# A change to a kernel

A Trainium2 kernel in raw Bass. Each change is traced through the code before it is run; then its result is given, and at the end why.

## The inputs

The reference program's inputs, by name, type and shape:

~~~text
x: float32 [3125, 128]
src: int32 [100000]
dst: int32 [100000]
edge_type_8: int32 [100000]
L0_gnn_W1: float32 [128, 128]
L0_gnn_b1: float32 [128]
L0_gnn_g1: float32 [128]
L0_gnn_beta1: float32 [128]
L0_gnn_W2: float32 [128, 128]
L0_gnn_b2: float32 [128]
L0_gnn_g2: float32 [128]
L0_gnn_beta2: float32 [128]
L0_gnn_W3: float32 [128, 128]
L0_gnn_b3: float32 [128]
L0_gnn_g3: float32 [128]
L0_gnn_beta3: float32 [128]
L1_gnn_W: float32 [128, 128]
L1_gnn_b: float32 [128]
L2_gnn_eps: float32 [1]
L2_gnn_W1: float32 [128, 128]
L2_gnn_b1: float32 [128]
L2_gnn_g1: float32 [128]
L2_gnn_beta1: float32 [128]
L2_gnn_W2: float32 [128, 128]
L2_gnn_b2: float32 [128]
L2_gnn_g2: float32 [128]
L2_gnn_beta2: float32 [128]
L3_gnn_W1: float32 [8, 128, 256]
L3_gnn_root1: float32 [128, 256]
L3_gnn_b1: float32 [256]
L3_gnn_W2: float32 [8, 256, 128]
L3_gnn_root2: float32 [256, 128]
L3_gnn_b2: float32 [128]
~~~

## The kernel

This version passes the check below. Parts that the changes do not touch are left out, as marked.

~~~python
from contextlib import ExitStack
import concourse.bass as bass
from concourse import mybir
ALU = mybir.AluOpType
ACT = mybir.ActivationFunctionType
AX = mybir.AxisListType
F32 = mybir.dt.float32
F16 = mybir.dt.float16
I32 = mybir.dt.int32
U32 = mybir.dt.uint32
P = 128
EPS = 1e-5
REL = 8
WA, WA_LOG2 = 16, 4
WR, WR_LOG2 = 64, 6
REGS = 32
# ... lines 17 to 23 stand in the diff
class Mark:
    def __init__(self, sem):
        self.sem, self.n = sem, 0
    def up(self, by=1):
        self.n += by
        return self.n
# ... lines 30 to 47 left out
def gnn_stack(nc, io, out):
    N, D = io["x"].shape
    E = io["src"].shape[0]
    NB = -(-N // P)
    NP = NB * P
    FULL = N // P
    TAILN = N - FULL * P
    T = -(-E // P)
    TB = -(-T // P)
    TFULL = (E // P) // P
    TROWS = E // P - TFULL * P
    TREST = E - (E // P) * P
    TLAST = T - TFULL * P
# ... lines 61 to 66 stand in the diff
    NCH = -(-NP // CH)
    chunk = [(c * CH, min(CH, NP - c * CH)) for c in range(NCH)]
    quads = [range(b, min(b + 4, NB)) for b in range(0, NB, 4)]
    NQ = len(quads)
    G = WR * REL // P
    GN = P // REL
    NW4 = NB * P // WR
    WPB = P // WR
    RR = REL + 1
    GB = WPB * G
    ctx = ExitStack()
    with ctx:
        def sem(name):
            return ctx.enter_context(nc.semaphore(name))
        def sb(name, shape, dt, where=None):
            return (where or ctx).enter_context(nc.sbuf_tensor(name, shape, dt))
# ... lines 83 to 88 stand in the diff
        ones_row = sb("ones_row", [1, P], F32)
        xres = sb("xres", [P, NB, D], F32)
        zT = sb("zT", [P, NP], F32)
        znode = zT[:, :].rearrange("p (b d) -> p b d", d=D)
        stats = sb("stats", [P, NB, 6], F32)
        mv = sb("mv", [P, NB, 2], F32)
        rstd = sb("rstd", [P, NB], F32)
        root = sb("root", [P, 2, NB], F32)
        nmr = sb("nmr", [P, NB], F32)
# ... lines 98 to 103 stand in the diff
        scr_c = nc.dram_tensor("scr_code", [P, JR], F32, kind="Internal").ap()
        table1 = nc.dram_tensor("table1", [NP, 2 * D], F16, kind="Internal").ap()
        table2 = nc.dram_tensor("table2", [NP * REL, 2 * D], F16, kind="Internal").ap()
# ... lines 107 to 115 left out
        def carve(shape, dt=F32):
            n = 1
            for k in shape[1:]:
                n *= k
            v = flat[0:shape[0], carved[0]:carved[0] + n]
            carved[0] += n
            shape = list(shape)
            if dt == F16:
                shape[-1] *= 2
            if dt != F32:
                v = v.bitcast(dt)
            if len(shape) == 3:
                v = v.rearrange("p (a b) -> p a b", b=shape[2])
            if len(shape) == 4:
                v = v.rearrange("p (a b c) -> p a b c", b=shape[2], c=shape[3])
            assert carved[0] <= NB * NP // 2
            return v
# ... lines 133 to 142 left out
        steps = carve([P, JA])
        steps16 = carve([P, JA // 2 + 1], F16)
        ends = carve([P, 4, TB])
        span = carve([P, 4, TB])
        tcol = carve([P, TB])
        tmp_i = carve([P, TB], I32)
        v_i = carve([P, 2, TB, P], I32)
        S_LO, S_HI, TYPE, D_LO, D_HI, TILE = 0, 1, 2, (3, 5), (4, 6), 7
        piece = carve([P, 8, TB, P // 2], F16)
        NPICK = 5
        pick = carve([P, 2 * NPICK, CH // 2], F16)
        exp_f = carve([P, 6, CH])
# ... lines 155 to 166 stand in the diff
        NC = NB * WA
        NG_LO = -(-JA // LG)
        own = ExitStack()
        iota = sb("iota", [P, NC], F16, own)
        minus_iota = sb("minus_iota", [P, P], F16, own)
        lo_hot = sb("lo_hot", [P, NLO, LG, P], F16, own)
        hi_hot = sb("hi_hot", [P, NHI, NC], F16, own)
        own.close()
        dense = ExitStack()
        split = sb("split", [P, NB, 2, D], F16, dense)
        hT = split[:, :, :, :].rearrange("p b s d -> p (b s d)").bitcast(F32)
        weights = sb("weights", [P, 7, D], F32, dense)
        deg = sb("deg", [P, NB], F32, dense)
        dinv = sb("dinv", [P, NB], F32, dense)
        W_NAMES = ["L0_gnn_W1", "L0_gnn_W2", "L0_gnn_W3", "L1_gnn_W", "L2_gnn_W1", "L2_gnn_W2"]
        WT = {name: weights[:, k, :] for k, name in enumerate(W_NAMES)}
# ... lines 183 to 198 stand in the diff
        w1_r = w1.rearrange("p (r o) -> p r o", o=H)
        w2_r = w2.rearrange("p (h r d) -> p h r d", r=RR, d=D)
        ones_all = carve([P, P])
        parts = carve([P, 2, REL * 2, D // 2], F16)
        w1p = sb("w1p", [P, 2, RR, H], F16, rel)
# ... lines 204 to 209 stand in the diff
        scales = sb("scales", [P, 2, 4], F32, rel)
        unscale = sb("unscale", [P, 8], F32, rel)
# ... lines 212 to 217 stand in the diff
        root_out = znode
        PRODUCTS = ((1, 0), (0, 1), (0, 0))
        W2C = REL * D
        assert W2C == 2 * CH
        x_in, param_in, prev_in, plan_out, weight_in = (
            sem(n) for n in ("x_in", "param_in", "prev_in", "plan_out", "weight_in"))
        tab_in = [sem(f"tab_in{i}") for i in range(3)]
        list_in, l3_in, table1_out, final_out = (sem(n) for n in ("list_in", "l3_in", "table1_out", "final_out"))
        table2_out = [sem(f"table2_out{i}") for i in range(2)]
        gathered = [sem(f"gathered{i}") for i in range(NG)]
        PARAMS = 16 * (len(ROW_NAMES) + len(COL_NAMES) + HB + 1)
        const_set, cleared, own_dve, own_act, own_pool = (
            sem(n) for n in ("const_set", "cleared", "own_dve", "own_act", "own_pool"))
        ends_set, picked_abs, picked_hot, picked, sums_read, rows_set, planned = (
            sem(n) for n in ("ends_set", "picked_abs", "picked_hot", "picked", "sums_read", "rows_set", "planned"))
        iotas_set, till_set, till_sum, ends_row, words_set, weight_set, gates_set, gate, pad_zero = (
            sem(n) for n in ("iotas_set", "till_set", "till_sum", "ends_row", "words_set", "weight_set", "gates_set", "gate",
                             "pad_zero"))
        low_pool, low_dve, high, crossed, evicted, window_free, selfed = (
            sem(n) for n in ("low_pool", "low_dve", "high", "crossed", "evicted", "window_free", "selfed"))
        turned = [sem(f"turned{t}") for t in range(2)]
        back_act = [sem(f"back_act{t}") for t in range(2)]
        back_dve = [sem(f"back_dve{t}") for t in range(2)]
        counted = [sem(f"counted{t}") for t in range(2)]
        degree_read = [sem(f"degree_read{t}") for t in range(2)]
        var_set, root_set, x_top, x_max = (sem(n) for n in ("var_set", "root_set", "x_top", "x_max"))
        pre_split, split_hi, split_lo, summed, z_act, projected, proj_read, normed, norm_act, norm_dve = (
            sem(n) for n in ("pre_split", "split_hi", "split_lo", "summed", "z_act", "projected", "proj_read",
                             "normed", "norm_act", "norm_dve"))
        w_turned, w_set, eps_set = (sem(n) for n in ("w_turned", "w_set", "eps_set"))
# ... lines 248 to 256 stand in the diff
            sem(n) for n in ("hid_sum", "hid_relu", "hid_high", "hid_low", "tab_sum", "root_sum", "tab_high", "tab_low",
# ... lines 258 to 263 stand in the diff
        NREL = len(PICKS) - NADJ
        SUMS_OF = ({0: [S_LO], 1: [S_HI], 2: [D_LO[0], D_HI[0]], 3: [TILE]},
# ... lines 266 to 308 left out
        def _(e):
# ... lines 310 to 328 left out
            least = e.alloc_register("least_free")
# ... lines 330 to 342 left out
            e.dma_start(index[:, :, :], scr_i).then_inc(list_in, 16)
            e.dma_start(code_r[:, :], scr_c).then_inc(list_in, 16)
            e.dma_start(win[:, :], scr_w).then_inc(list_in, 16)
            e.dma_start(w1_r[:, 0:REL, :], io["L3_gnn_W1"].rearrange("r k o -> k r o")).then_inc(l3_in, 16)
            e.dma_start(w1_r[:, REL, :], io["L3_gnn_root1"]).then_inc(l3_in, 16)
            for h in range(HB):
                e.dma_start(w2_r[:, h, 0:REL, :],
                            io["L3_gnn_W2"][:, h * P:h * P + P, :].rearrange("r k o -> k r o")).then_inc(l3_in, 16)
            e.dma_start(w2_r[:, :, REL, :], io["L3_gnn_root2"].rearrange("(h k) o -> k h o", k=P)).then_inc(l3_in, 16)
            for i, quad in enumerate(quads):
                q0, q1 = quad[0], quad[-1] + 1
# ... lines 354 to 364 stand in the diff
                n_act += sum(final_by_act(b) for b in quad)
                n_dve += sum(not final_by_act(b) for b in quad)
# ... lines 367 to 371 left out
                else:
                    if q0 < FULL:
                        e.dma_start(out[q0 * P:FULL * P, :].rearrange("(b p) d -> p b d", p=P),
                                    xres[:, q0:FULL, :]).then_inc(final_out, 16)
                    e.dma_start(out[FULL * P:N, :], xres[0:TAILN, FULL, :]).then_inc(final_out, 16)
# ... lines 377 to 388 stand in the diff
                    rws = P if b < TFULL else TLAST
                    np_ = c * TB + b
# ... lines 391 to 394 left out
                    for i, kinds in SUMS_OF[k].items():
                        for q in kinds:
                            m = e.matmul(bank[4 * side + i][:, 0:n], piece[0:rws, q, b, :], pick[0:rws, 2 * s + 1, 0:n],
# ... lines 398 to 400 left out
            words = [e.alloc_register(f"banks_of{i}") for i in range(WORDS)]
            e.wait_ge(words_set, 1)
            for j in range(JA):
# ... lines 404 to 413 left out
                word = e.snap(words[w % WORDS], min_val=0, max_val=NWIN ** FIELDS - 1)
# ... lines 415 to 499 left out
            e.transpose(bank[7][:, 0:P], WT["L1_gnn_W"], ident[:, :]).then_inc(w_turned, 1)
# ... lines 501 to 509 left out
            for b in range(NB):
                m = e.transpose(bank[b // 4 % 7][:, b % 4 * P:b % 4 * P + P], cur[:, b * P:b * P + P], ident[:, :])
                if b % 4 == 3 or b == NB - 1:
# ... lines 513 to 530 stand in the diff
            starts = [0, RR, 14, 16, 24]
            bits = {starts[i] + p: (i, p) for i, (_, _, pieces) in enumerate(SQUARES) for p in range(len(pieces))}
            def between(t):
                if t in bits:
                    i, p = bits[t]
                    _, to, pieces = SQUARES[i]
                    if t == 0:
                        e.wait_ge(squared, 4)
                        e.wait_ge(ones_set, 1)
                    if p == 0 and i >= 2:
                        e.wait_ge(bound_set, {2: 2, 3: 1, 4: 3}[i])
                    v = pieces[p]
                    e.matmul(to[:, 0:v.shape[1]], ones_all[:, :], v, start=(p == 0), stop=(p == len(pieces) - 1),
                             skip_group_check=True).then_inc(square_sum, 1)
# ... lines 545 to 588 left out
            e.wait_ge(w_low, RR + HB * RR)
# ... lines 590 to 597 left out
                table_rows(nb)
            e.wait_ge(tab_low, 2 * NB)
# ... lines 600 to 606 stand in the diff
                    e.wait_ge(stats_read, before + 1)
                e.matmul(to, ident[:, :], root_out[:, nb, :], start=True, stop=False, skip_group_check=True)
                for w in range(nb * WPB, (nb + 1) * WPB):
# ... lines 610 to 612 left out
                    for g in slots:
                        m = e.matmul(to, place[:, w % WPB * G, :], sums[:, w, g, 0:D], start=False,
                                     stop=(w % WPB == WPB - 1 and g == 3), skip_group_check=True)
                m.then_inc(placed, 1)
        @block.gpsimd
        def _(e):
            e.memset(ident[:, :], 0.0).then_inc(const_set, 1)
# ... lines 620 to 646 left out
            e.partition_all_reduce(small[:, 7:8], small[:, 6:7], P, bass.bass_isa.ReduceOp.max).then_inc(x_max, 1)
            e.wait_ge(summed, NCH * 5)
# ... lines 649 to 663 stand in the diff
                    s = j % NG
                    if base + j >= NG:
                        e.wait_ge(scattered, base + j - NG + 1 if j >= NG else base)
                    e.indirect_dma_start(
                        gath[:, s, 0:2 * D], None, table,
                        bass.IndirectOffsetOnAxis(ap=index[:, which, j:j + 1].bitcast(U32), axis=0)).then_inc(gathered[s], 16)
            e.wait_ge(list_in, 48)
# ... lines 671 to 679 stand in the diff
            e.wait_ge(inv_set, 2)
            for w in range(NW4):
                e.tensor_scalar(sums[:, w, 2, 0:D], sums[:, w, 2, 0:D], inv[:, w * G + 2:w * G + 3], None,
                                ALU.mult).then_inc(scaled_pool, 1)
        @block.scalar
        def _(e):
            for k, name in enumerate(ROW_NAMES):
                e.dma_start(rows[:, k, :],
                            io[name].rearrange("(a d) -> a d", a=1).broadcast_to([P, D])).then_inc(param_in, 16)
# ... lines 689 to 703 left out
            for c, (k, a0, n) in enumerate(PICKS):
                for b in range(TB):
# ... lines 706 to 708 left out
                    e.activation(pick[:, 2 * (np_ % NPICK), 0:n], steps16[:, a0:a0 + n], ACT.Abs,
                                 bias=span[:, 2 * k, b:b + 1], scale=1.0).then_inc(picked_abs, 1)
            for i in range(NWIN):
# ... lines 712 to 714 left out
                if b == 4:
                    e.wait_ge(sums_read, len(PICKS))
# ... lines 717 to 723 stand in the diff
                k = w % REGS
                if k == 0:
                    n = min(REGS, NWA - w)
                    e.load(end_regs[0:n], end_row[:, w:w + n])
                e.reg_alu(least, end_regs[k], 1, ALU.max)
                e.wait_ge(crossed, least)
                v = bank[(w + 1) % NWIN][:, 0:NC]
                e.activation(adj[:, :, w * WA:(w + 1) * WA], v.rearrange("p (h n) -> p h n", n=WA), ACT.Copy).then_inc(evicted, 1)
                if w < NWA - NWIN:
                    e.wait_ge(evicted, w + 1)
                    e.activation(v, v, ACT.Copy, scale=0.0).then_inc(window_free, 1)
# ... lines 735 to 761 left out
            def normalize(dst, src, quad):
                for b in quad:
                    if b % 2:
                        e.activation(dst[:, b, :], src[:, b, :], ACT.Identity, bias=nmr[:, b:b + 1],
                                     scale=rstd[:, b:b + 1]).then_inc(norm_act, 1)
# ... lines 767 to 821 left out
            for layer in (1, 2):
                for c, (c0, n) in enumerate(chunk):
                    e.wait_ge(mlp_sum, NCH * (layer - 1) + c + 1)
                    e.activation(nxt[:, c0:c0 + n], bank[c][:, 0:n], ACT.Identity, bias=COL[f"L2_gnn_b{layer}"],
                                 scale=1.0).then_inc(mlp_out, 1)
# ... lines 827 to 830 left out
                e.activation(nxt[:, 0:half], nxt[:, 0:half], ACT.Relu, bias=small[:, 8:9],
                             scale=small[:, 6:7]).then_inc(mlp_relu, 1)
                e.activation(nxt[:, half:NP], nxt[:, half:NP], ACT.Relu, bias=small[:, 8:9],
                             scale=small[:, 6:7]).then_inc(mlp_relu, 1)
# ... lines 835 to 837 left out
            for quad in quads:
                normalize(xres, xres, quad)
                dves += sum(b % 2 == 0 for b in quad)
# ... lines 841 to 846 stand in the diff
            e.activation(sqb, colp[:, 8:8 + HB], ACT.Square).then_inc(squared, 1)
# ... lines 848 to 860 stand in the diff
                for h in range(2):
                    v = bank[h][:, :].rearrange("p (r n) -> p r n", n=WR)
                    hi = rowT[:, s, 0, 0:REL, h * WR:(h + 1) * WR]
                    e.wait_ge(row_turned, 2 * nb + h + 1)
                    if h == 0 and nb >= 2:
                        e.wait_ge(hid_sum, nb - 1)
                    e.activation(hi, v, ACT.Copy).then_inc(row_high, 1)
                e.wait_ge(x_turned, nb + 1)
                e.activation(rowT[:, s, 0, REL, :], bank[2][:, 0:P], ACT.Copy, scale=FX).then_inc(x_high, 1)
            def hidden(nb):
# ... lines 871 to 874 left out
                for o in range(HB):
                    e.activation(h32[:, o, :], bank[3][:, o * P:o * P + P], ACT.Relu, bias=unscale[:, 4 + o:5 + o],
                                 scale=unscale[:, 0:1]).then_inc(hid_relu, 1)
# ... lines 878 to 881 left out
            def table_rows(nb):
                s = nb % 2
                for y in range(2):
# ... lines 885 to 888 left out
                    e.activation(rows2[:, :, 0, :], bank[4 + y].rearrange("p (r d) -> p r d", d=D), ACT.Identity,
                                 scale=unscale[:, 2:3]).then_inc(tab_high, 1)
# ... lines 891 to 893 left out
            for nb in range(NB):
                if nb + 1 < NB:
                    hidden(nb + 1)
# ... lines 897 to 902 stand in the diff
                    e.activation(sums[:, w, g, 0:D], sums[:, w, g, 0:D], ACT.Identity,
                                 scale=inv[:, w * G + g:w * G + g + 1]).then_inc(scaled_act, 1)
            def final_rows(b0, b1):
                for b in range(b0, b1):
                    if final_by_act(b):
                        e.activation(xres[:, b, :], final_place(b)[1], ACT.Identity,
                                     bias=nmr[:, b:b + 1], scale=rstd[:, b:b + 1]).then_inc(norm_act, 1)
# ... lines 910 to 916 left out
        def _(e):
# ... lines 918 to 945 left out
            for k, lg, W in ((0, WA_LOG2, WA), (1, WR_LOG2, WR)):
# ... lines 947 to 956 left out
                e.scalar_tensor_tensor(out=v_i[:, 0, :, :], in0=tile3, scalar=float(W), in1=tab_i[:, 1, :, :],
                                       op0=ALU.mult, op1=ALU.add).then_inc(own_dve, 1)
# ... lines 959 to 961 left out
            e.memset(ends[0:1, 1:4:2, 0:1], -1.0).then_inc(own_dve, 1)
            a = own.up()
            e.wait_ge(own_dve, a)
            e.tensor_tensor(span[:, 0:4:2, :], ends[:, 0:4:2, :], ends[:, 1:4:2, :], ALU.add).then_inc(own_dve, 1)
            e.wait_ge(own_dve, own.up())
            e.tensor_scalar(span[:, 0:4:2, :], span[:, 0:4:2, :], -0.5, -0.5, ALU.mult, ALU.add).then_inc(own_dve, 1)
            own.up()
            e.tensor_tensor(span[:, 1:4:2, :], ends[:, 0:4:2, :], ends[:, 1:4:2, :], ALU.subtract).then_inc(own_dve, 1)
            e.wait_ge(own_dve, own.up())
# ... lines 971 to 982 stand in the diff
                W = (WA, WR)[k]
                sets = bank[4 * (c % 2):4 * (c % 2) + 4]
                st = steps[:, a0:a0 + n]
                PLACE, GE, IN, WIN, X, Y = (exp_f[:, i, 0:n] for i in range(6))
                e.wait_ge(picked, TB * (c + 1))
                e.wait_ge(own_dve, own.n)
                e.scalar_tensor_tensor(out=PLACE, in0=st, scalar=-float(W), in1=sets[2][:, 0:n], op0=ALU.mult,
                                       op1=ALU.add).then_inc(own_dve, 1)
                at_place = own.up()
                e.scalar_tensor_tensor(out=WIN, in0=sets[3][:, 0:n], scalar=-1.0, in1=st, op0=ALU.mult,
                                       op1=ALU.add).then_inc(own_dve, 1)
# ... lines 994 to 1091 left out
            e.wait_ge(evicted, NWA)
            e.wait_ge(pad_zero, 1)
# ... lines 1094 to 1100 stand in the diff
                for k, p in enumerate(TURNS[t]):
                    i, j0, n = p["i"], p["j0"], p["n"]
                    if "dve" in (p["a"], p["b"]):
                        e.wait_ge(turned[t], k + 1)
                    if p["a"] == "dve":
                        e.tensor_copy(adj[:, j0:j0 + n, i * P:i * P + P],
                                      flip(bank[p["pa"]].bitcast(F16), n)).then_inc(back_dve[t], 1)
                    if p["b"] == "dve":
                        e.tensor_copy(adj[:, i, j0 * P:(j0 + n) * P],
                                      bank[p["pb"]].bitcast(F16)[:, 0:n * P]).then_inc(back_dve[t], 1)
# ... lines 1111 to 1231 left out
            for layer in (1, 2, 3):
                bias = ROW[f"L0_gnn_b{layer}"]
                scale = small[:, 2 * layer:2 * layer + 1]
# ... lines 1235 to 1301 left out
            for layer in (1, 2):
# ... lines 1303 to 1312 left out
                e.wait_ge(own_dve, own.up())
                e.tensor_tensor(small[:, 7:8], mv[:, 0, 0:1], small[:, 6:7], ALU.mult).then_inc(own_dve, 1)
# ... lines 1315 to 1320 stand in the diff
                e.tensor_tensor(xres[:, b0:b0 + n, :], xres[:, b0:b0 + n, :],
                                bank[i % 7][:, 0:n * P].rearrange("p (b d) -> p b d", d=P), ALU.add).then_inc(own_dve, 1)
# ... lines 1323 to 1327 left out
            for quad in quads:
                normalize(xres, xres, quad)
                e.wait_ge(norm_act, normal_acts.n)
# ... lines 1331 to 1362 stand in the diff
                e.wait_ge(own_dve, own.up())
                e.tensor_scalar(inv[:, :], inv[:, :], factor, None, ALU.mult).then_inc(inv_set, 1)
                e.wait_ge(inv_set, which + 1)
            SUMMED = {}
            total = 0
# ... lines 1368 to 1373 stand in the diff
                    e.tensor_reduce(bound[:, 8:9], bank[6][:, 0:H], AX.X, ALU.add).then_inc(bound_set, 1)
                elif t == 12:
                    e.wait_ge(square_sum, SUMMED["B1"])
                    e.tensor_reduce(bound[:, 1:2], bank[7][:, 0:HB], AX.X, ALU.add).then_inc(bound_set, 1)
                elif t == 13:
                    e.wait_ge(bound_set, 2)
                    e.scalar_tensor_tensor(out=bound[:, 2:3], in0=bound[:, 8:9], scalar=float(RR * D), in1=bound[:, 1:2],
                                           op0=ALU.mult, op1=ALU.add).then_inc(own_dve, 1)
                    own.up()
                elif t in (18, 20):
                    q = (t - 18) // 2
                    e.wait_ge(square_sum, SUMMED[f"w2{q}"])
                    e.tensor_reduce(bound[:, 3 + q:4 + q], bank[7 - q][:, :], AX.X, ALU.max).then_inc(own_dve, 1)
# ... lines 1387 to 1390 left out
                elif t == 26:
                    e.wait_ge(square_sum, SUMMED["R2"])
                    e.tensor_reduce(bound[:, 7:8], bank[7][:, 0:HB * D], AX.X, ALU.add).then_inc(bound_set, 1)
                elif t == 27:
                    e.wait_ge(bound_set, 5)
                    e.tensor_reduce(bound[:, 10:11], bound[:, 5:8], AX.X, ALU.add).then_inc(own_dve, 1)
                    own.up()
                elif t == 28:
                    e.wait_ge(own_dve, own.n)
                    e.tensor_reduce(bound[:, 0:1], bound[:, 3:5], AX.X, ALU.max).then_inc(own_dve, 1)
                    own.up()
                elif t == 29:
                    e.wait_ge(own_dve, own.n)
                    e.tensor_scalar(bound[:, 9:10], bound[:, 2:3], 2.0, None, ALU.mult).then_inc(own_dve, 1)
                    own.up()
# ... lines 1406 to 1413 stand in the diff
                elif t == 33:
                    e.wait_ge(own_dve, own.n)
                    e.tensor_scalar(boundi[:, :], bound[:, 12:16].bitcast(I32), 0x7F800000, None,
                                    ALU.bitwise_and).then_inc(own_dve, 1)
                    own.up()
                elif t == 34:
                    e.wait_ge(own_dve, own.n)
                    e.tensor_scalar(scales[:, 1, :], boundi[:, :].bitcast(F32), 2.0 ** -14, None,
                                    ALU.mult).then_inc(own_dve, 1)
                    own.up()
                elif t == 35:
                    e.wait_ge(own_dve, own.n)
                    e.reciprocal(scales[:, 0, :], scales[:, 1, :]).then_inc(scale_set, 1)
                elif t == 36:
                    e.wait_ge(scale_set, 1)
                    e.scalar_tensor_tensor(out=unscale[:, 0:1], in0=scales[:, 0, 1:2], scalar=1.0 / FX,
                                           in1=scales[:, 1, 0:1], op0=ALU.mult, op1=ALU.mult).then_inc(own_dve, 1)
                    own.up()
                elif t == 37:
                    e.tensor_tensor(unscale[:, 1:2], scales[:, 1, 1:2], scales[:, 1, 2:3], ALU.mult).then_inc(own_dve, 1)
                    own.up()
                elif t == 38:
                    e.wait_ge(own_dve, own.n)
                    e.tensor_tensor(unscale[:, 2:3], unscale[:, 1:2], scales[:, 0, 3:4], ALU.mult).then_inc(own_dve, 1)
                    own.up()
                elif t == 39:
# ... lines 1440 to 1457 stand in the diff
                                inv[:, g0:g0 + GB].unsqueeze(2).broadcast_to([P, GB, D]), ALU.mult).then_inc(row_scaled, 1)
            e.wait_ge(sums_zero, 1)
            e.wait_ge(list_in, 48)
            e.wait_ge(rel_set, 2)
            relation_sums(0, 1.0)
            def turn_rows(nb):
                s = nb % 2
                for h in range(2):
# ... lines 1466 to 1468 left out
                    e.tensor_tensor(lo, v, hi, ALU.subtract).then_inc(row_low, 1)
# ... lines 1470 to 1476 left out
            def table_rows(nb):
# ... lines 1478 to 1485 left out
                e.scalar_tensor_tensor(out=root_out[:, nb, :], in0=bank[6][:, 0:P], scalar=unscale[:, 1:2],
                                       in1=ROW["L3_gnn_b2"], op0=ALU.mult, op1=ALU.add).then_inc(root_read, 1)
# ... lines 1488 to 1492 left out
            for nb in range(NB):
# ... lines 1494 to 1497 left out
                if nb + 3 < NB:
                    scale_rows(nb + 3)
# ... lines 1500 to 1506 stand in the diff
                    if g == 1:
                        e.wait_ge(scaled_act, slots_of(w)[3])
                    else:
                        e.wait_ge(scaled_pool, w + 1)
                    e.scalar_tensor_tensor(out=sums[:, w, g, 0:D], in0=sums[:, w, g, 0:D],
                                           scalar=inv[:, w * G + g:w * G + g + 1], in1=sums[:, w, g - 1, 0:D],
                                           op0=ALU.mult, op1=ALU.add).then_inc(slots_added, 1)
# ... lines 1514 to 1536 left out
def kernel(**inputs):
# ... lines 1538 to 1543 left out
    for name in _INS:
        a = _np.ascontiguousarray(inputs[name])
        arrays[f"in_{name}_dram"] = a
        io[name] = nc.dram_tensor(f"in_{name}_dram", a.shape, _mybir.dt.from_np(a.dtype), kind="ExternalInput").ap()
# ... lines 1548 to 1552 left out
~~~

## The check

Each version is built for the chip and then run in the instruction-level simulator with its race detector on. The run must end, and the outputs must be finite and agree with the reference within bounds. A version can fail by a data race, a semaphore race, a deadlock, NaN or inf, wrong values, a read of memory that it has not written, or a refusal by the build. The simulator fills memory that was never written with NaN and refuses most reads of bytes that still belong to an earlier tile. The race detector takes semaphore waits and drains, with what follows from them, as order. Queue order serves between TensorE's matmuls and transposes, except in the row-tile case below; on another engine it does not order a compute instruction's write after an earlier compute instruction's read, whatever the distance. It also counts as data races, when nothing orders them, two engines on one PSUM bank and 32-partition quadrant, reads included; two matmuls from different row tiles of one tiling mode into one bank and quadrant; and two Pool instructions in which different Q7 cores both read or both write the same 16 partitions, the cores being counted from each operand's start partition. A wait on an engine's compute instruction covers its earlier compute instructions. Most reads of SBUF or PSUM bytes last written under another tensor's name are refused, padding included.

## Change 1, to the kernel above

~~~diff
--- before.py
+++ after.py
@@ -17,7 +17,7 @@
 POOL_SHARE = (2, 5)
 WORDS = 8
 FIELDS = 8
-AHEAD = 4
+REL_FIELDS = 16
 FX = 1024.0
 ROWS_FIRST = 8
 EARLY = 3
@@ -61,6 +61,10 @@
     NWA = -(-N // WA)
     JA = T + NWA - 1
     JR = T + -(-N // WR) - 1
+    NPAIR = 2
+    GATE = 2
+    RWORD = -(-JR // REL_FIELDS)
+    RGATE = -(-JR // GATE)
     H = io["L3_gnn_W1"].shape[2]
     HB = H // P
     CH = 512
@@ -83,6 +87,7 @@
         banks = ctx.enter_context(nc.psum_tensor("banks", [P, 8, CH], F32))
         bank = [banks[:, i, :] for i in range(8)]
         pair = [banks[:, 2 * i:2 * i + 2, :].rearrange("p a b -> p (a b)") for i in range(4)]
+        pairs = banks[:, :, :].rearrange("p (a b) c -> p a (b c)", b=2)
         ident = sb("ident", [P, P], F32)
         ident16 = sb("ident16", [P, P], F16)
         ones16 = sb("ones16", [P, 1], F16)
@@ -98,6 +103,8 @@
         small = sb("small", [P, 16], F32)
         smalli = sb("smalli", [P, 2], I32)
         rows = sb("rows", [P, 12, D], F32)
+        NWR = -(-N // WR)
+        rel_end_row = sb("rel_end_row", [1, NWR], I32)
         colp = sb("colp", [P, 16], F32)
         scr_w = nc.dram_tensor("scr_windows", [1, JR], I32, kind="Internal").ap()
         scr_i = nc.dram_tensor("scr_index", [P, 2, JR], I32, kind="Internal").ap()
@@ -155,12 +162,11 @@
         out_i = carve([P, 2, CH], I32)
         out_c = carve([P, CH])
         wrow_i = carve([1, CH], I32)
-        till = carve([P, TB, NWA // 2], F16)
+        till = carve([P, TB, (NWA + NWR + 1) // 2], F16)
         win_pad = carve([P, NWORD, FIELDS])
         turn_i = carve([P, NWORD, FIELDS], I32)
         weight = carve([P, FIELDS])
         word_f = carve([P, NWORD])
-        assert NWA % 2 == 0
         LG = 4
         NLO, NHI, NWIN = 8, 8, 8
         AHEAD_LO, AHEAD_HI = 5, 6
@@ -183,16 +189,16 @@
         dense.close()
         rel = ExitStack()
         carved[0] = 0
-        NG = 6
-        NPAIR = 3
+        NG, NH = 8, 8
         sums = carve([P, NW4, G, D + 1])
         gath = carve([P, NG, D + 1], F16)
-        hot = carve([P, NG, G * P // 2], F16)
+        hot = carve([P, NH, G * P // 2], F16)
         iota_r = carve([P, G * P // 2], F16)
         index = carve([P, 2, JR], I32)
         code_r = carve([P, JR])
         win = carve([1, JR], I32)
-        place = carve([P, REL, P])
+        rel_gate_row = carve([1, RGATE], I32)
+        rel_word_row = carve([1, RWORD], I32)
         inv = carve([P, NW4 * G])
         w1 = carve([P, RR * H])
         w2 = carve([P, HB * RR * D])
@@ -204,6 +210,7 @@
         w2p = w1.bitcast(F16).rearrange("p (q h r d) -> p q h r d", q=2, h=HB, r=RR)
         rowT = w2.bitcast(F16).rearrange("p (s q r n) -> p s q r n", s=2, q=2, r=RR)
         hTp = sb("hTp", [P, 2, 2, HB, P], F16, rel)
+        place = sb("place", [P, REL, P], F32, rel)
         h32 = sb("h32", [P, HB, P], F32, rel)
         bound = sb("bound", [P, 16], F32, rel)
         boundi = sb("boundi", [P, 4], I32, rel)
@@ -212,6 +219,14 @@
         rel.close()
         adj_ctx.close()
         sums_g = sums[:, :, :, :].rearrange("p w g d -> p (w g) d")
+        sums_0 = sums_g.rearrange("p k d -> p (k d)")
+        NPAD = RWORD * REL_FIELDS
+        bit_i = sums_0[0:1, 0:NPAD].bitcast(I32)
+        bit_f = sums_0[0:1, NPAD:2 * NPAD].rearrange("p (a b) -> p a b", b=REL_FIELDS)
+        bit_sum = sums_0[0:1, 2 * NPAD:2 * NPAD + RWORD]
+        bit_weight = sums_0[0:1, 2 * NPAD + RWORD:2 * NPAD + RWORD + REL_FIELDS]
+        zero = sums[:, NW4 - 1, :, :]
+        assert NWR < NW4 and 2 * NPAD + RWORD + REL_FIELDS <= NWR * G * (D + 1)
         sq1, sqr = zT[:, 0:RR * H], zT[:, RR * H:RR * H + HB * D]
         sq2 = w1p.rearrange("p q r o -> p (q r o)").bitcast(F32)[:, 0:HB * REL * D]
         sqb = h32[:, 0, 0:HB]
@@ -248,9 +263,11 @@
         mlp_sum, mlp_out, mlp_scale, mlp_relu, mlp_turned, x_added = (
             sem(n) for n in ("mlp_sum", "mlp_out", "mlp_scale", "mlp_relu", "mlp_turned", "x_added"))
         rel_set, place_set, ones_set, sums_zero = (sem(n) for n in ("rel_set", "place_set", "ones_set", "sums_zero"))
-        hot_set, scattered, accumulated = (sem(n) for n in ("hot_set", "scattered", "accumulated"))
-        squared, square_sum, bound_set, bound_root, scale_set, w_high, w_low = (
-            sem(n) for n in ("squared", "square_sum", "bound_set", "bound_root", "scale_set", "w_high", "w_low"))
+        hot_set, scattered, emptied, bits_ready, rel_words_set, rel_gates_set, rel_gate = (
+            sem(n) for n in ("hot_set", "scattered", "emptied", "bits_ready", "rel_words_set", "rel_gates_set", "rel_gate"))
+        pair_free = [sem(f"pair_free{p}") for p in range(2)]
+        squared, square_sum, bound_set, scale_set, w_high, w_low = (
+            sem(n) for n in ("squared", "square_sum", "bound_set", "scale_set", "w_high", "w_low"))
         row_scaled, row_turned, row_high, row_low, x_turned, x_high, x_low = (
             sem(n) for n in ("row_scaled", "row_turned", "row_high", "row_low", "x_turned", "x_high", "x_low"))
         hid_sum, hid_relu, hid_high, hid_low, tab_sum, root_sum, tab_high, tab_low, root_read, root_ready = (
@@ -258,6 +275,8 @@
                              "root_read", "root_ready"))
         inv_set, scaled_act, scaled_pool, slots_added, placed, stats_read = (
             sem(n) for n in ("inv_set", "scaled_act", "scaled_pool", "slots_added", "placed", "stats_read"))
+        def pair_sums(c):
+            return pair[c].rearrange("p (g d) -> p g d", g=G)[:, :, 0:D + 1]
         PICKS = [(0, a0, min(CH, JA - a0)) for a0 in range(0, JA, CH)]
         NADJ = len(PICKS)
         PICKS += [(1, a0, min(CH, JR - a0)) for a0 in range(0, JR, CH)]
@@ -354,11 +373,23 @@
                 e.wait_ge(split_lo, NQ * 5 + i + 1)
                 e.dma_start(table1[q0 * P:q1 * P, :].rearrange("(b p) f -> p b f", p=P),
                             split[:, q0:q1, :, :].rearrange("p b q d -> p b (q d)")).then_inc(table1_out, 16)
+            rel_regs = [e.alloc_register(f"rel_gate{i}") for i in range(WORDS)]
+            def open_gates(which):
+                for g in range(RGATE):
+                    if g % WORDS == 0:
+                        n = min(WORDS, RGATE - g)
+                        e.load(rel_regs[0:n], rel_gate_row[:, g:g + n])
+                    e.reg_alu(least, rel_regs[g % WORDS], 1, ALU.max)
+                    e.wait_ge(pair_free[which], least)
+                    e.sem_inc(rel_gate, 1)
+            e.wait_ge(rel_gates_set, 1)
+            open_gates(0)
             for nb in range(NB):
                 s = nb % 2
                 e.wait_ge(tab_low, 2 * nb + 2)
                 e.dma_start(table2[nb * P * REL:(nb + 1) * P * REL, :].rearrange("(p r) f -> p (r f)", r=REL),
                             parts[:, s, :, :].rearrange("p r d -> p (r d)")).then_inc(table2_out[s], 16)
+            open_gates(1)
             n_dve, n_act = 0, 0
             for i, quad in enumerate(quads):
                 q0, q1 = quad[0], quad[-1] + 1
@@ -377,12 +408,13 @@
             e.wait_ge(final_out, 16 * (NQ + (quads[-1][0] < FULL)))
         @block.tensor
         def _(e):
-            e.wait_ge(till_set, TB)
+            e.wait_ge(till_set, 2 * TB)
             for b in range(TB):
                 rws = P if b < TFULL else TLAST
-                m = e.matmul(bank[0][0:1, 0:NWA], ones16[0:rws, :], till[0:rws, b, :], start=(b == 0), stop=(b == TB - 1))
+                m = e.matmul(bank[0][0:1, 0:NWA + NWR], ones16[0:rws, :], till[0:rws, b, 0:NWA + NWR], start=(b == 0),
+                             stop=(b == TB - 1))
             m.then_inc(till_sum, 1)
-            e.wait_ge(ends_row, 1)
+            e.wait_ge(ends_row, 2)
             for c, (k, a0, n) in enumerate(PICKS):
                 side = c % 2
                 for b in range(TB):
@@ -513,18 +545,24 @@
                     m.then_inc(mlp_turned, 1)
             def scatter(which):
                 base = which * JR
+                e.wait_ge(rel_words_set, 1)
                 for j in range(JR):
-                    s = j % NG
+                    s, w = j % NG, j // REL_FIELDS
+                    if j % (REL_FIELDS * WORDS) == 0:
+                        n = min(WORDS, RWORD - w)
+                        e.load(words[0:n], rel_word_row[:, w:w + n])
+                    if j % GATE == 0:
+                        e.wait_ge(rel_gate, which * RGATE + j // GATE + 1)
                     uses = which * (-(-(JR - s) // NG)) + j // NG + 1
                     e.wait_ge(gathered[s], 16 * uses)
                     e.wait_ge(hot_set, base + j + 1)
-                    if j >= NPAIR:
-                        e.wait_ge(accumulated, base + j - NPAIR + 1)
-                    ps = pair[j % NPAIR]
+                    word = e.snap(words[w % WORDS], min_val=0, max_val=2 ** REL_FIELDS - 1)
+                    c = e.snap(word // 2 ** (j % REL_FIELDS) % NPAIR, min_val=0, max_val=NPAIR - 1)
+                    ps = pairs[:, bass.ds(c, 1), :].rearrange("p o n -> p (o n)")
                     for g in range(G):
                         for q, (a, b) in enumerate([(D, 2 * D + 1), (0, D)]):
-                            m = e.matmul(ps[:, g * CH // 2:g * CH // 2 + b - a], hot[:, s, g * P:g * P + P],
-                                         gath[:, s, a:b], start=(q == 0), stop=(q == 1), skip_group_check=True)
+                            m = e.matmul(ps[:, g * CH // 2:g * CH // 2 + b - a], hot[:, j % NH, g * P:g * P + P],
+                                         gath[:, s, a:b], start=False, stop=True, skip_group_check=True)
                     m.then_inc(scattered, 1)
                     if which == 0 and j >= REGS:
                         between(j - REGS)
@@ -600,7 +638,7 @@
             scatter(1)
             e.wait_ge(place_set, WPB * P // WR)
             e.wait_ge(root_ready, 1)
-            e.wait_ge(accumulated, 2 * JR)
+            e.wait_ge(emptied, 2 * NWR)
             for nb in range(NB):
                 before, to = final_place(nb)
                 if before is not None:
@@ -649,15 +687,11 @@
             e.memset(gath[:, :, :], 1.0).then_inc(rel_set, 1)
             e.iota(iota_r[:, :], pattern=[[1, G * P]], base=0, channel_multiplier=0,
                    allow_small_or_imprecise_dtypes=True).then_inc(rel_set, 1)
-            e.memset(place[:, :, :], 0.0).then_inc(own_pool, 1)
-            e.wait_ge(own_pool, 1)
-            for a in range(0, P, WR):
-                for w in range(WPB):
-                    e.tensor_copy(place[a:a + WR, w * G:(w + 1) * G, w * WR:(w + 1) * WR],
-                                  ident[a:a + WR, a:a + WR].unsqueeze(1).broadcast_to([WR, G, WR])).then_inc(place_set, 1)
-                    e.wait_ge(place_set, a // WR * WPB + w + 1)
             e.memset(ones_all[:, :], 1.0).then_inc(ones_set, 1)
-            e.memset(sums[:, :, :, :], 0.0).then_inc(sums_zero, 1)
+            e.memset(zero, 0.0).then_inc(sums_zero, 1)
+            e.memset(bit_i[:, JR:NPAD], 0).then_inc(bits_ready, 1)
+            for k in range(REL_FIELDS):
+                e.memset(bit_weight[:, k:k + 1], float(2 ** k)).then_inc(bits_ready, 1)
             def gather(which, table):
                 base = which * JR
                 for j in range(JR):
@@ -671,9 +705,14 @@
             e.wait_ge(rel_set, 2)
             e.wait_ge(table1_out, 16 * NQ)
             gather(0, table1)
-            for nb in range(NB):
-                e.wait_ge(row_turned, 2 * nb + 2)
-                e.memset(sums_g[:, nb * GB:(nb + 1) * GB, :], 0.0).then_inc(sums_zero, 1)
+            e.wait_ge(scattered, JR)
+            e.memset(place[:, :, :], 0.0).then_inc(own_pool, 1)
+            e.wait_ge(own_pool, 1)
+            for a in range(0, P, WR):
+                for w in range(WPB):
+                    e.tensor_copy(place[a:a + WR, w * G:(w + 1) * G, w * WR:(w + 1) * WR],
+                                  ident[a:a + WR, a:a + WR].unsqueeze(1).broadcast_to([WR, G, WR])).then_inc(place_set, 1)
+                    e.wait_ge(place_set, a // WR * WPB + w + 1)
             for s in range(2):
                 e.wait_ge(table2_out[s], 16 * ((NB - s + 1) // 2))
             gather(1, table2)
@@ -717,7 +756,7 @@
                 e.activation(bank[b][:, 0:NC], steps16[:, 0:NC], ACT.Copy, scale=0.0).then_inc(window_free, 1)
             e.wait_ge(planned, NADJ)
             e.wait_ge(plan_out, 48 * NREL)
-            e.wait_ge(ends_row, 1)
+            e.wait_ge(ends_row, 2)
             end_regs = [e.alloc_register(f"window_end{i}") for i in range(REGS)]
             least = e.alloc_register("least_crossed")
             for w in range(NWA):
@@ -841,6 +880,25 @@
                 e.wait_ge(norm_dve, dves)
                 e.wait_ge(norm_act, normals.n)
                 split_high(xres, quad, FX)
+            def clear_pairs(which):
+                for c in range(NPAIR):
+                    e.activation(pair_sums(c), zero, ACT.Copy).then_inc(pair_free[which], 1)
+            def empty_pairs(which):
+                for w in range(NWR):
+                    k = w % WORDS
+                    if k == 0:
+                        n = min(WORDS, NWR - w)
+                        e.load(end_regs[0:n], rel_end_row[:, w:w + n])
+                    e.reg_alu(least, end_regs[k], 1, ALU.max)
+                    if which:
+                        e.reg_alu(least, least, which * JR, ALU.add)
+                    e.wait_ge(scattered, least)
+                    e.activation(sums[:, w, :, :], pair_sums(w % NPAIR), ACT.Copy).then_inc(emptied, 1)
+                    if w < NWR - NPAIR:
+                        e.wait_ge(emptied, which * NWR + w + 1)
+                        e.activation(pair_sums(w % NPAIR), zero, ACT.Copy).then_inc(pair_free[which], 1)
+            e.wait_ge(sums_zero, 1)
+            clear_pairs(0)
             e.wait_ge(l3_in, 16 * (3 + HB))
             e.wait_ge(table1_out, 16 * NQ)
             e.activation(sq1[:, :], w1[:, :], ACT.Square).then_inc(squared, 1)
@@ -848,13 +906,8 @@
             e.activation(sqr.rearrange("p (h d) -> p h d", d=D), w2_r[:, :, REL, :], ACT.Square).then_inc(squared, 1)
             e.activation(sq2.rearrange("p (h c) -> p h c", h=HB), w2_r[:, :, 0:REL, :].rearrange("p h r d -> p h (r d)"),
                          ACT.Square).then_inc(squared, 1)
-            e.wait_ge(bound_set, 6)
-            e.activation(bound[:, 12:16], bound[:, 8:12], ACT.Sqrt).then_inc(bound_root, 1)
-            e.wait_ge(scale_set, 1)
-            e.activation(w1p[:, 0, :, :].rearrange("p r o -> p (r o)"), w1[:, :], ACT.Identity,
-                         scale=scales[:, 0, 0:1]).then_inc(w_high, 1)
-            e.wait_ge(w_low, RR)
-            e.activation(w2p[:, 0, :, :, :], w2_r[:, :, :, :], ACT.Identity, scale=scales[:, 0, 2:3]).then_inc(w_high, 1)
+            e.wait_ge(rel_words_set, 1)
+            empty_pairs(0)
             e.wait_ge(w_low, RR + HB * RR)
             def turn_rows(nb):
                 s = nb % 2
@@ -897,6 +950,10 @@
                 if nb + 2 < NB:
                     turn_rows(nb + 2)
                 table_rows(nb)
+            e.wait_ge(row_low, 2 * NB)
+            e.wait_ge(x_low, NB)
+            clear_pairs(1)
+            empty_pairs(1)
             e.wait_ge(inv_set, 2)
             for w in range(NW4):
                 for g in slots_of(w)[0]:
@@ -971,12 +1028,19 @@
             e.tensor_scalar(span[:, 1:4:2, :], span[:, 1:4:2, :], 0.5, None, ALU.mult).then_inc(ends_set, 1)
             e.tensor_tensor(ends[:, 1, :], ends[:, 0, :], tcol[:, :], ALU.subtract).then_inc(own_dve, 1)
             e.wait_ge(own_dve, own.up())
+            e.tensor_tensor(ends[:, 3, :], ends[:, 2, :], tcol[:, :], ALU.subtract).then_inc(own_dve, 1)
             for b in range(TB):
-                e.tensor_scalar(till[:, b, :], steps16[:, 0:NWA], ends[:, 1, b:b + 1], None, ALU.is_ge).then_inc(till_set, 1)
+                e.tensor_scalar(till[:, b, 0:NWA], steps16[:, 0:NWA], ends[:, 1, b:b + 1], None, ALU.is_ge).then_inc(till_set, 1)
+            e.wait_ge(own_dve, own.up())
+            for b in range(TB):
+                e.tensor_scalar(till[:, b, NWA:NWA + NWR], steps16[:, 0:NWR], ends[:, 3, b:b + 1], None,
+                                ALU.is_ge).then_inc(till_set, 1)
             e.memset(win_pad[:, :, :], 0.0).then_inc(own_dve, 1)
             own.up()
             e.wait_ge(till_sum, 1)
             e.scalar_tensor_tensor(out=end_row, in0=bank[0][0:1, 0:NWA], scalar=1.0, in1=steps[0:1, 0:NWA],
+                                   op0=ALU.add, op1=ALU.add).then_inc(ends_row, 1)
+            e.scalar_tensor_tensor(out=rel_end_row[:, :], in0=bank[0][0:1, NWA:NWA + NWR], scalar=1.0, in1=steps[0:1, 0:NWR],
                                    op0=ALU.add, op1=ALU.add).then_inc(ends_row, 1)
             def expand(c):
                 k, a0, n = PICKS[c]
@@ -1094,7 +1158,6 @@
             for b in range(NB):
                 a = e.tensor_tensor(adj[:, b, b * P:b * P + P], adj[:, b, b * P:b * P + P], ident16[:, :], ALU.add)
             a.then_inc(selfed, 1)
-            regs = [e.alloc_register(f"window{i}") for i in range(REGS)]
             variances, highs, lows = Mark(var_set), Mark(split_hi), Mark(split_lo)
             projections, normals, normal_acts, norms = Mark(projected), Mark(norm_dve), Mark(norm_act), Mark(normed)
             def turn(t):
@@ -1315,6 +1378,22 @@
                 e.wait_ge(own_dve, own.up())
                 e.tensor_tensor(small[:, 8:9], COL[f"L2_gnn_beta{layer}"], small[:, 7:8], ALU.subtract).then_inc(mlp_scale, 1)
                 cur, nxt = nxt, cur
+            e.wait_ge(list_in, 48)
+            e.wait_ge(bits_ready, 1 + REL_FIELDS)
+            e.tensor_scalar(bit_i[:, 0:JR], win[:, :], NPAIR - 1, None, ALU.bitwise_and).then_inc(own_dve, 1)
+            own.up()
+            e.tensor_scalar(rel_gate_row[:, 0:JR // GATE], win[:, GATE - 1:JR:GATE], 1, None, ALU.add).then_inc(own_dve, 1)
+            own.up()
+            if JR % GATE:
+                e.tensor_scalar(rel_gate_row[:, JR // GATE:RGATE], win[:, JR - 1:JR], 1, None, ALU.add).then_inc(own_dve, 1)
+                own.up()
+            e.wait_ge(own_dve, own.n)
+            e.tensor_tensor(bit_f, bit_i.rearrange("p (a b) -> p a b", b=REL_FIELDS),
+                            bit_weight.unsqueeze(1).broadcast_to([1, RWORD, REL_FIELDS]), ALU.mult).then_inc(rel_gates_set, 1)
+            e.wait_ge(rel_gates_set, 1)
+            e.tensor_reduce(bit_sum, bit_f, AX.X, ALU.add).then_inc(own_dve, 1)
+            e.wait_ge(own_dve, own.up())
+            e.tensor_copy(rel_word_row[:, :], bit_sum).then_inc(rel_words_set, 1)
             for i, quad in enumerate(quads):
                 b0, n = quad[0], len(quad)
                 e.wait_ge(mlp_turned, i + 1)
@@ -1331,32 +1410,17 @@
                 e.wait_ge(norm_dve, normals.n)
                 split_low(xres, quad, FX)
             def one_hot(which, j):
-                s, base = j % NG, which * JR
-                if base + j >= NG:
-                    e.wait_ge(scattered, base + j - NG + 1 if j >= NG else base)
+                s, base = j % NH, which * JR
+                if base + j >= NH:
+                    e.wait_ge(scattered, base + j - NH + 1 if j >= NH else base)
                 e.tensor_scalar(hot[:, s, :], iota_r[:, :], code_r[:, j:j + 1], None, ALU.is_equal).then_inc(hot_set, 1)
             def relation_sums(which, factor):
-                base = which * JR
-                for j in range(AHEAD):
+                for j in range(JR):
                     one_hot(which, j)
-                for j in range(JR):
-                    ps = pair[j % NPAIR]
-                    if j % REGS == 0:
-                        n = min(REGS, JR - j)
-                        e.load(regs[0:n], win[0:1, j:j + n])
-                    e.wait_ge(scattered, base + j + 1)
-                    if j:
-                        e.wait_ge(accumulated, base + j)
-                    c = e.snap(regs[j % REGS], min_val=0, max_val=NW4 - 1)
-                    a = sums[:, bass.ds(c, 1), :, :].rearrange("p o g d -> p (o g) d")
-                    e.tensor_tensor(a, a, ps[:, :].rearrange("p (g d) -> p g d", g=G)[:, :, 0:D + 1],
-                                    ALU.add).then_inc(accumulated, 1)
-                    if j + AHEAD < JR:
-                        one_hot(which, j + AHEAD)
                     if which == 0 and j >= REGS:
                         between(j - REGS)
                 cnt = sums[:, :, :, D].rearrange("p w g -> p (w g)")
-                e.wait_ge(accumulated, base + JR)
+                e.wait_ge(emptied, (which + 1) * NWR)
                 e.tensor_scalar(inv[:, :], cnt, 1.0, None, ALU.max).then_inc(own_dve, 1)
                 e.wait_ge(own_dve, own.up())
                 e.reciprocal(inv[:, :], inv[:, :]).then_inc(own_dve, 1)
@@ -1368,6 +1432,7 @@
             for name, _, pieces in SQUARES:
                 total += len(pieces)
                 SUMMED[name] = total
+            SECOND = 41 + 2 * RR
             def between(t):
                 if t == 10:
                     e.wait_ge(square_sum, SUMMED["W1"])
@@ -1406,8 +1471,16 @@
                 elif t == 30:
                     e.wait_ge(own_dve, own.n)
                     e.tensor_tensor(bound[:, 11:12], bound[:, 9:10], bound[:, 0:1], ALU.mult).then_inc(bound_set, 1)
+                elif t == 31:
+                    e.wait_ge(bound_set, 6)
+                    e.tensor_scalar(bound[:, 12:16].bitcast(I32), bound[:, 8:12].bitcast(I32), 1, 0x7FC00000,
+                                    ALU.logical_shift_right, ALU.bitwise_and).then_inc(own_dve, 1)
+                    e.wait_ge(own_dve, own.up())
+                    e.tensor_scalar(bound[:, 12:16].bitcast(I32), bound[:, 12:16].bitcast(I32), 0x1FC00000, None,
+                                    ALU.add).then_inc(own_dve, 1)
+                    own.up()
                 elif t == 32:
-                    e.wait_ge(bound_root, 1)
+                    e.wait_ge(own_dve, own.n)
                     e.tensor_scalar(bound[:, 12:16], bound[:, 12:16], 2.0 ** -50, 2.0 ** 60, ALU.max,
                                     ALU.min).then_inc(own_dve, 1)
                     own.up()
@@ -1440,18 +1513,24 @@
                     e.tensor_scalar(unscale[:, 4:4 + HB], colp[:, 8:8 + HB], scales[:, 0, 1:2], None,
                                     ALU.mult).then_inc(own_dve, 1)
                     own.up()
-                elif 41 <= t < 41 + RR:
-                    r = t - 41
-                    if r == 0:
-                        e.wait_ge(w_high, 1)
-                    e.scalar_tensor_tensor(out=w1p[:, 1, r, :], in0=w1_r[:, r, :], scalar=scales[:, 0, 0:1],
-                                           in1=w1p[:, 0, r, :], op0=ALU.mult, op1=ALU.subtract).then_inc(w_low, 1)
-                elif 42 + RR <= t < 42 + RR + HB * RR:
-                    h, r = divmod(t - 42 - RR, RR)
-                    if h == 0 and r == 0:
-                        e.wait_ge(w_high, 2)
-                    e.scalar_tensor_tensor(out=w2p[:, 1, h, r, :], in0=w2_r[:, h, r, :], scalar=scales[:, 0, 2:3],
-                                           in1=w2p[:, 0, h, r, :], op0=ALU.mult, op1=ALU.subtract).then_inc(w_low, 1)
+                elif 41 <= t < 41 + 2 * RR:
+                    r = (t - 41) // 2
+                    if t % 2:
+                        e.tensor_scalar(w1p[:, 0, r, :], w1_r[:, r, :], scales[:, 0, 0:1], None, ALU.mult).then_inc(w_high, 1)
+                    else:
+                        e.wait_ge(w_high, r + 1)
+                        e.scalar_tensor_tensor(out=w1p[:, 1, r, :], in0=w1_r[:, r, :], scalar=scales[:, 0, 0:1],
+                                               in1=w1p[:, 0, r, :], op0=ALU.mult, op1=ALU.subtract).then_inc(w_low, 1)
+                elif SECOND <= t < SECOND + 2 * HB * RR:
+                    k = (t - SECOND) // 2
+                    h, r = divmod(k, RR)
+                    if (t - SECOND) % 2 == 0:
+                        e.tensor_scalar(w2p[:, 0, h, r, :], w2_r[:, h, r, :], scales[:, 0, 2:3], None,
+                                        ALU.mult).then_inc(w_high, 1)
+                    else:
+                        e.wait_ge(w_high, RR + k + 1)
+                        e.scalar_tensor_tensor(out=w2p[:, 1, h, r, :], in0=w2_r[:, h, r, :], scalar=scales[:, 0, 2:3],
+                                               in1=w2p[:, 0, h, r, :], op0=ALU.mult, op1=ALU.subtract).then_inc(w_low, 1)
             def scale_rows(nb):
                 g0 = nb * GB
                 e.tensor_tensor(sums_g[:, g0:g0 + GB, 0:D], sums_g[:, g0:g0 + GB, 0:D],
@@ -1500,7 +1579,6 @@
                 table_rows(nb)
             e.wait_ge(root_read, NB)
             e.tensor_tensor(root_out, root_out, xres[:, :, :], ALU.add).then_inc(root_ready, 1)
-            e.wait_ge(sums_zero, 1 + NB)
             relation_sums(1, scales[:, 1, 3:4])
             def add_slots(w):
                 for g in slots_of(w)[1]:
~~~

### Trace

1. The hunks in order.
- Constants: AHEAD goes; REL_FIELDS=16, GATE=2, RWORD, RGATE are new, and NPAIR goes from 3 to 2.
- PSUM view `pairs`; SBUF tensor `rel_end_row`; `till` widened by NWR columns.
- NG=NH=8; `rel_gate_row` and `rel_word_row` are carved; `place` leaves the carve for its own tensor in `rel`.
- Bit scratch and `zero` are views of `sums`.
- Semaphores: emptied, bits_ready, rel_words_set, rel_gates_set, rel_gate, pair_free[2]; accumulated and bound_root go.
- SP gets `open_gates`. PE scatters with start=False into a pair chosen at run time. Pool builds `place` later and no longer clears all of `sums`.
- ACT gets `clear_pairs` and `empty_pairs` and loses Sqrt and w_high. DVE makes the ends, the words, a bitwise square root, and both halves of the weight split.

2. Ends. Is `ends[:, 3, :]` overwritten too early? The span subtract that reads it is followed by `e.wait_ge(own_dve, own.up())`, and so is the next subtract. The second till loop waits for the write. PE waits for `till_set, 2 * TB`, and the consumers of the two rows wait for `ends_row, 2`. Each tile covers entries s+1..e, and the window of entry j is j - t. The last entry of window w is therefore w + count(tiles ended by w), and the end is that plus 1, which is the formula written. At w=NWR-1 it equals JR only if the last tile's end is padded past the windows. Those lines are left out; the existing `end_row` uses the same formula against a JA of the same form.

3. Gates. `rel_gate_row[g]` is win[last j of the gate]+1. `clear_pairs` brings pair_free to 2 (windows 0 and 1), and each later clear after emptying w opens w+2, giving w+3. Does a gate of two entries stall on itself? For j=2g the gate needs win[j+1]+1, at most win[j]+2, so window win[j]-1 must be emptied. That window ends at or before entry j-1, already scattered. So it never waits on an entry behind its own gate. The top window is JR-1-(T-1)=NWR-1, and clears reach NWR. An odd JR gets its last gate from the `JR % GATE` branch.

4. Word row. The parity bits times 1..32768 sum to at most 65535, exact in fp32. Pool zeroes the padding and sets the weights; DVE waits for `bits_ready, 17` and `list_in, 48`. If JR were a multiple of 16 the padding slice would be empty; JR is 830, so it is not. The scratch lies in windows below NWR by the assert. ACT overwrites it only after `rel_words_set`, which rides on DVE's last read of it. On PE, `word // 2 ** (j % 16) % 2` is win[j] & 1, the same pair that ACT empties as `w % NPAIR`.

5. PSUM accumulation. Is start=False safe on banks 0..3? The Trainium skill's PSUM page says a matmul without the first flag adds where the written bit is set and overwrites where it is clear, and that ACT writes leave the bits alone, so a seed of 0 is safe either way. `clear_pairs` writes exactly the 4×129 columns the matmuls use, from `zero`. The second product covers 128 of them; the count column comes from the first.

6. PSUM ordering. ACT drains pair w%2 after `scattered` reaches the end, then `e.wait_ge(emptied, which * NWR + w + 1)` precedes the clear, closing its own write after read. PE reuses the pair through pair_free, SP and rel_gate. Meanwhile PE writes the other pair, in different banks, and the squares use banks 6 and 7. Before `clear_pairs(0)`, ACT has waited for the last norm_dve, which follows DVE's reads of the MLP banks. Before `clear_pairs(1)`, `row_low, 2 * NB` and `x_low, NB` cover the turned rows. The hidden bank 3 was read into h32, whose later products feed the table sums; the waits of that chain are partly left out.

7. `zero` window. NWR < NW4 leaves window NW4-1 untouched by `empty_pairs`. Pass 0 scales it by 1/max(0,1)=1, so it stays zero for the second clear. ACT and Pool scale it again only after `inv_set, 2`, which follows `emptied, 2 * NWR`. Removing the block memset loses nothing, because each lower window is fully overwritten. Its wait on row_turned is replaced by row_low.

8. hot and gath with 8 slots: at j=8 `one_hot` waits scattered ≥ 1. In pass 1, j<8 waits ≥ JR. The count `uses` has NG=8 too. DVE may now lead PE by up to 8 entries. At t=14 (j=46) PE waits for bound_set 2, which DVE gives at t=10 and t=12. At t=12 DVE waits for B1, which PE adds at t=9, with hot 41 already set. No cycle.

9. Square root at t=31: `(bits >> 1) & 0x7FC00000` plus 0x1FC00000 are multiples of 2^22 below 2^31, exact in the engine's fp32 add. The exponent is floor((E+127)/2), that of the true root, and t=33 keeps only the exponent.

10. Weight split. Does removing ACT's `e.wait_ge(w_low, RR)` break the overlay `w2p = w1.bitcast(F16)`? The DVE queue alone does not order a write after a read. At t=58 the wait is `w_high, 9`, the instruction of t=57, so every read up to t=57 is covered. At t=59 w2p[0,0,0] overwrites the front of w1, read at t=41 and 42, hence covered. The only uncovered read is t=58, row r=8 at the end of w1. From t=60 on, `w_high, RR + 1` covers that too. For w1p over sq2, the R2 wait at t=26 comes after PE's reads. All pieces need JR ≥ 32+59+2·HB·RR, 127 at HB=2; JR is 830, which fits.

11. `place` is 4 KiB in `rel`, on memory that `dense` used. Pool writes it after `scattered, JR` and after table1_out, all former readers being past. The memset fills it under its own name. PE waits for place_set 4, which is 2×2 copies. In the carve 1024 words leave, and about 770 + 0.56·JR enter, so growth is small.

12. Weighing. No printed line leaves a race or a cycle. What remains open lies in unprinted lines: the padding of the last tile's end. The riskiest new access is DVE's write of w2p over w1, closed by `e.wait_ge(w_high, r + 1)` at r=8; next is the PSUM reuse, closed by `e.wait_ge(pair_free[which], least)`. The forecast is a pass, with a hang at the last window as the likeliest alternative.

Verdict before the run: it passes the check (chance of passing: 75 in 100).

### Result

The version passed the check. It also gave the right result on a Trainium2 chip.

## Why change 1 passed

A near version failed with a data race:

~~~text
PsumBankConflict: PSUM bank conflict (core 0): PE WRITE(banks) and the earlier Activation WRITE(banks) both use PSUM bank 0, partitions 0-31, and nothing orders them: the earlier instruction is Activation instruction #815 and engine PE is only synchronized with Activation instructions through #814.
Prior Instruction I-100315 : ACT Activation wait:S[emptied]>=49 out=[dt.float32@banks_set:[[4096, 128], [256, 4], [1, 129]]] in=[dt.float32@adj_set+25284:[[40000, 128], [1, 516]], 0, 1, 0] func=ActivationFunctionType.Copy  update:S[pair_free0]++1
[cut]
~~~

From that version to this one:

~~~diff
--- before.py
+++ after.py
@@ -895,6 +895,7 @@
                     e.wait_ge(scattered, least)
                     e.activation(sums[:, w, :, :], pair_sums(w % NPAIR), ACT.Copy).then_inc(emptied, 1)
-                    e.wait_ge(emptied, which * NWR + w + 1)
-                    e.activation(pair_sums(w % NPAIR), zero, ACT.Copy).then_inc(pair_free[which], 1)
+                    if w < NWR - NPAIR:
+                        e.wait_ge(emptied, which * NWR + w + 1)
+                        e.activation(pair_sums(w % NPAIR), zero, ACT.Copy).then_inc(pair_free[which], 1)
             e.wait_ge(sums_zero, 1)
             clear_pairs(0)
~~~

The new scheme is most easily broken at the handoff after pass 0, where PE goes back to banks 0 to 3 for other work. The last event with a waiter there is the evacuation: DVE's `e.wait_ge(emptied, (which + 1) * NWR)` leads through `inv` to the row scaling that PE's later work needs. `if w < NWR - NPAIR` lets no clear follow it.

Without that line, windows NWR-2 and NWR-1 are cleared as well. The highest gate is win[JR-1]+1 = NWR, while pair_free would rise to NWR+2, so no wait on pair_free covers those two clears. The clear after window NWR-2 is ordered all the same, since the evacuation of window NWR-1 follows it on ACT and DVE waits for that one; the clear after window NWR-1 is covered by nothing.

The message fits. Its source offset 25284 = 49·516 is window NW4-1, so NW4 = 50, and the assert leaves NWR below 50. `wait:S[emptied]>=49` in pass 0 is then w = 48 with NWR = 49: the last clear, into banks 0 and 1. PE is synchronized only through #814, likely that window's evacuation; the clear is #815. The PE write is not named; likely it is a row transpose, since ACT reads `bank[h]` in `turn_rows`.

The deciding rule, two engines on one bank and quadrant with nothing ordering them, comes from the message, and the PSUM page makes it a real collision on trn2 if the two accesses happen at the same time. The near version on a chip: not run.

The trace in hindsight. The forecast was right. Step 3 comes nearest to the deciding count: clears reach NWR and no gate asks for more. Step 6 orders pair reuse within a pass and the moments before each `clear_pairs`, but does not test the handoff after `empty_pairs(0)` to PE's next use of banks 0 and 1; there the near version broke, and the guard `if w < NWR - NPAIR` is never quoted.

The run settles step 2's doubt about the last tile's end. Steps 2, 4, 6, 10 and 11 rested partly on left-out lines.

To carry over. When a ring of PSUM banks is cleared ahead for reuse, compare the number of clears with the highest count any wait asks for. A clear beyond it, with no later instruction of its engine that is waited on, is unordered against the next engine's use of that bank, even if the evacuation before it is waited on.
